# A change to a kernel

A Trainium2 kernel in raw Bass. Each change is traced through the code before it is run; then its result is given, and at the end why.

## The inputs

From the reference program:

~~~python
kernel_name = 'mk_prb_d1_jaxref_r8_3b51a7'
_drawn_inputs = setup_inputs
def setup_inputs(seed: int=0):
    np.random.seed(seed)
    _w = jnp.asarray
    def _L0_attn_setup():
        import jax, jax.numpy as jnp
        import numpy as np
        B, S, D, H = (2, 256, 256, 16)
        HD = D // H
        key = jax.random.key(seed)
        ks = jax.random.split(key, 5)
        scale = 0.02
        return {'hidden_states': jax.random.normal(ks[0], (B, S, D), dtype=jnp.float32), 'Wqkv_w': jax.random.normal(ks[1], (3 * D, D), dtype=jnp.float32) * scale, 'Wqkv_b': jax.random.normal(ks[2], (3 * D,), dtype=jnp.float32) * scale, 'out_w': jax.random.normal(ks[3], (D, D), dtype=jnp.float32) * scale, 'out_b': jax.random.normal(ks[4], (D,), dtype=jnp.float32) * scale}
    _L0_attn_in = _L0_attn_setup()
    def _L0_ffn_setup():
        import jax, jax.numpy as jnp
        import numpy as np
        CAP_FACTOR = 1.25
        MIN_CAPACITY = 4
        def _capacity(num_tokens, num_experts):
            cap = int(np.floor(CAP_FACTOR * num_tokens / num_experts))
            cap += cap % 2
            return max(cap, MIN_CAPACITY)
        key = jax.random.key(seed)
        k1, k2, k3, k4 = jax.random.split(key, 4)
        B, S, H, I, E = (4, 256, 256, 1024, 8)
        inputs = jax.random.normal(k1, (B, S, H), dtype=jnp.float32)
        gate_weight = jax.random.normal(k2, (E, H), dtype=jnp.float32) * np.sqrt(0.1 / H)
        wi = jax.random.normal(k3, (E, H, I), dtype=jnp.float32) * np.sqrt(0.1 / H)
        wo = jax.random.normal(k4, (E, I, H), dtype=jnp.float32) * np.sqrt(0.1 / I)
        return {'inputs': inputs, 'gate_weight': gate_weight, 'wi': wi, 'wo': wo}
    _L0_ffn_in = _L0_ffn_setup()
    _d = {'L0_attn_hidden_states': _L0_attn_in['hidden_states'], 'L0_attn_Wqkv_w': _L0_attn_in['Wqkv_w'], 'L0_attn_Wqkv_b': _L0_attn_in['Wqkv_b'], 'L0_attn_out_w': _L0_attn_in['out_w'], 'L0_attn_out_b': _L0_attn_in['out_b'], 'L0_ffn_gate_weight': _L0_ffn_in['gate_weight'], 'L0_ffn_wi': _L0_ffn_in['wi'], 'L0_ffn_wo': _L0_ffn_in['wo']}
    _x0 = _d['L0_attn_hidden_states']
    _d['L0_attn_hidden_states'] = jax.random.normal(jax.random.fold_in(jax.random.key(seed), 1), (4, 512, 256), dtype=_x0.dtype)
    del _x0
    return _d
def setup_inputs(seed=0):
    import zlib
    import numpy as np
    out = dict(_drawn_inputs(seed))
    spreads = {}
    factors = {'L0_attn_Wqkv_w': 8.0,
     'L0_attn_Wqkv_b': 7.451,
     'L0_attn_out_w': 5.837,
     'L0_attn_out_b': 12.34,
     'L0_ffn_gate_weight': 5.624,
     'L0_ffn_wi': 5.288,
     'L0_ffn_wo': 5.146}
    for name, (base, spread) in spreads.items():
        noise = np.random.default_rng([zlib.crc32(name.encode()), seed]).standard_normal(out[name].shape)
        drawn = base * np.exp(spread * noise) if base else spread * noise
        out[name] = jnp.asarray(drawn.astype(out[name].dtype))
    for name, factor in factors.items():
        out[name] = (out[name] * factor).astype(out[name].dtype)
    return out
~~~

## The kernel

This version passes the check below. Parts that the changes do not touch are left out, as marked.

~~~python
from contextlib import ExitStack
import concourse.bass as bass
from concourse import mybir
F32 = mybir.dt.float32
F32R = mybir.dt.float32r
BF16 = mybir.dt.bfloat16
I32 = mybir.dt.int32
ALU = mybir.AluOpType
ACT = mybir.ActivationFunctionType
AX_X = mybir.AxisListType.X
P = 128
Q_TERMS = (0, 0, 1, 1, 0, 2)
# ... lines 13 to 15 left out
def after(index, limit):
    return index > limit if isinstance(index, int) else True
def transformer_block(nc, x_in, wqkv_in, bqkv_in, wo_in, bo_in, gate_in, wi_in, wout_in, out):
    B, S, D = x_in.shape
    T = B * S
    NT = T // P
    TB = S // P
    KT = D // P
    H = 16
    HD = D // H
    E, _, FF = wi_in.shape
    CAP = int(1.25 * T / E)
    CAP += CAP % 2
    FT = FF // P
    HALF = FT // 2
    SLOTS = E * CAP
    EPS = 1e-5
    SCALE = float(HD) ** -0.5
    NTERM = len(Q_TERMS)
    MAX_ROW = NTERM * HD
    ROWS = MAX_ROW + 2
    HG = 4
    GROUPS = B * H // HG
    PAIRS = GROUPS // 2
    GPB = H // HG
# ... lines 41 to 46 stand in the diff
    with ctx:
        def sem(name):
            return ctx.enter_context(nc.semaphore(name))
        base = (nc.sbuf_base + 31) // 32 * 32
        ARENA = 206 * 1024
        ctx.enter_context(nc.sbuf_tensor("arena", [P, ARENA // 4], F32))
        cursor = [0]
        def place(name, shape, dtype, at=None):
            size = 2 if dtype == BF16 else 4
            for n in shape[1:]:
                size *= n
            size = (size + 31) // 32 * 32
            offset = cursor[0] if at is None else at
            tensor = nc.alloc_sbuf_tensor_at(name, shape, dtype, offset=base + offset)
            if at is None:
                cursor[0] += size
                assert cursor[0] <= ARENA, (name, cursor[0])
            return tensor, offset + size
        def new(name, shape, dtype):
            return place(name, shape, dtype)[0]
        acc = new("acc", [P, NT, D], F32)
        xn = new("xn", [P, NT, D], F32)
# ... lines 69 to 72 left out
        stack = new("stack", [P, 4 * STACK], BF16)
        xT_h, at = place("xT_h", [P, B, KT, S], F32R, r_stack)
        xT_l, at = place("xT_l", [P, B, KT, S], F32R, at)
        r_second = r_stack + 4 * STACK
        wi_h, at = place("wi_h", [P, KT, FF], F32R, r_second)
        wi_l, at = place("wi_l", [P, KT, FF], F32R, at)
        wo_h, at = place("wo_h", [P, FT, D], F32R, at)
        wo_l, at = place("wo_l", [P, FT, D], F32R, at)
        assert at == r_second + 4 * STACK
# ... lines 82 to 96 stand in the diff
        ctxT_h, at = place("ctxT_h", [P, S], F32R, at)
        ctxT_l, at = place("ctxT_l", [P, S], F32R, at)
        vslot, at = place("vslot", [P, 2, TB, HG, 32], F32, at)
        mrow, at = place("mrow", [32, 2, P], BF16, at)
        negm, at = place("negm", [P, 2, HG * TB], F32, at)
        mpart, at = place("mpart", [P, 2, 2, HG * TB], BF16, at)
        rsum, at = place("rsum", [P, 2, TB, HG], F32, at)
# ... lines 104 to 107 left out
        xd = new("xd", [P, 3, D], F32)
        gate_rows = place("gate_rows", [E, D], F32, cursor[0])[0]
        xdT_h = new("xdT_h", [P, KT, CAP], F32R)
        xdT_l = new("xdT_l", [P, KT, CAP], F32R)
        wo_rows = place("wo_rows", [P, KT, D], F32, cursor[0])[0]
        g32 = new("g32", [P, 2, CAP], F32)
        r_yT = cursor[0]
        yT = new("yT", [P, KT, CAP], F32)
# ... lines 116 to 122 stand in the diff
        bvb, at = place("bvb", [P, KT, P], F32, r_rows)
        bvb_h, at = place("bvb_h", [P, KT, P], F32R, at)
        bvb_l, at = place("bvb_l", [P, KT, P], F32R, at)
        assert at <= cursor[0]
        ident = new("ident", [P, P], F32)
# ... lines 128 to 133 stand in the diff
        stats = new("stats", [P, TB, 6], F32)
        mv = new("mv", [P, B, TB, 2], F32)
        vare = new("vare", [P, B, TB], F32)
        rstd = new("rstd", [P, B, TB], F32)
        descend = new("descend", [P, E], F32)
        starts = new("starts", [P, E], F32)
        onehb = new("onehb", [P, NT, E], BF16)
        c_a = new("c_a", [P, NT], F32)
        c_b = new("c_b", [P, NT], F32)
        c_c = new("c_c", [P, NT], F32)
        c_d = new("c_d", [P, NT], F32)
        keep = new("keep", [P, NT], F32)
        weight = new("weight", [P, NT], F32)
        dump_i = new("dump_i", [P, NT], I32)
        dump = new("dump", [P, NT], F32)
        to_slot = new("to_slot", [P, NT], I32)
        from_slot = new("from_slot", [P, NT], I32)
        y_tok = xn
        ps = ctx.enter_context(nc.psum_tensor("ps", [P, 8, 512], F32))
        parts_d = nc.dram_tensor("parts_scratch", [B, 2, 3, D, S], BF16).ap()
        xd_d = nc.dram_tensor("slots_scratch", [SLOTS + T, D], F32).ap()
        yd_d = nc.dram_tensor("expert_rows_scratch", [SLOTS, D], F32).ap()
        d_x = [sem(f"d_x{b}") for b in range(B)]
        d_w, d_small, d_zero = sem("d_w"), sem("d_small"), sem("d_zero")
        s_const, s_pool = sem("s_const"), sem("s_pool")
        s_ln, s_var, s_root, s_xn = sem("s_ln"), sem("s_var"), sem("s_root"), sem("s_xn")
# ... lines 160 to 171 stand in the diff
        s_yhalf = sem("s_yhalf")
        d_xd, s_xdT, s_xdh, s_xdl = sem("d_xd"), sem("s_xdT"), sem("s_xdh"), sem("s_xdl")
# ... lines 174 to 180 stand in the diff
        d_mrow = [sem("d_mrow0"), sem("d_mrow1")]
        s_st, s_exp, s_pv, s_po = sem("s_st"), sem("s_exp"), sem("s_pv"), sem("s_po")
        s_pt, s_rs, s_ctx = sem("s_pt"), sem("s_rs"), sem("s_ctx")
        s_cT, s_cTh, s_cTl = sem("s_cT"), sem("s_cTh"), sem("s_cTl")
        s_op, s_acc, d_out = sem("s_op"), sem("s_acc"), sem("d_out")
# ... lines 186 to 194 left out
        N_QK = B * QK_TILES
        def stack_at(pair, is_k):
            p4 = pair % 4
            return p4 * 2 * HG * S + (p4 // 2) * STACK + (STACK if is_k else 0)
        def wait_used(eng, k, e):
            if k < 2:
                eng.wait_ge(s_h, FT * e + HALF * (k + 1))
# ... lines 202 to 208 stand in the diff
            for b in range(B):
                sp.dma_start(acc[:, b * TB:(b + 1) * TB, :], x_tiles[b]).then_inc(d_x[b], 16)
            def load_piece(k, e):
                if after(e, 0):
                    sp.wait_ge(w_lo[k], e)
                if k < 2:
                    src = wi_flat[:, bass.ds(e * KT, KT), (k % 2) * HALF * P:(k % 2 + 1) * HALF * P]
                else:
# ... lines 217 to 224 stand in the diff
            def store_rows(e):
                sp.wait_ge(s_yr, 2 * e + 2)
# ... lines 227 to 241 stand in the diff
            def expert(e):
                if before(e, E - 2):
                    load_rows(e + 2)
                if after(e, 0):
                    store_rows(e - 1)
# ... lines 247 to 255 left out
            expert(E - 2)
            def load_stack(b):
                for which, terms in enumerate((Q_TERMS, K_TERMS)):
                    for r, part in enumerate(terms):
                        at = (b % 2) * 2 * STACK + which * STACK
# ... lines 261 to 268 stand in the diff
            wait_used(sp, 3, E - 1)
            sp.wait_ge(d_stack, 16 * STACK_LOADS)
            load_stack(1)
            def load_max(g, hg):
                sp.wait_ge(s_mev, g + 1)
                at = (g // GPB % 2) * 2 * STACK + hg * HG * S
                for r in range(2):
                    dst = stack[MAX_ROW + r:MAX_ROW + r + 1, at:at + HG * S].rearrange("r (c t) -> r c t", t=P)
                    sp.dma_start(dst, mrow[16 * r:16 * r + 16, g % 2, :]).then_inc(d_mrow[g % 2], 16)
            load_max(0, 0)
            for b in range(B):
                for hg in range(GPB):
# ... lines 281 to 283 left out
                    if hg == 3 and b + 2 < B:
                        sp.wait_ge(s_exp, 16 * GPB * (b + 1) + 2)
                        sp.wait_ge(d_stack, 16 * STACK_LOADS * (b + 2))
                        load_stack(b + 2)
                    if hg == 2 and b > 0:
                        sp.wait_ge(s_acc, GPB * b + 2)
                        sp.dma_start(out_tiles[b - 1], acc[:, (b - 1) * TB:b * TB, :]).then_inc(d_out, 16)
            sp.wait_ge(s_acc, GPB * B + 2)
            sp.dma_start(out_tiles[B - 1], acc[:, (B - 1) * TB:, :]).then_inc(d_out, 16)
            sp.wait_ge(d_out, 16 * B)
        @block.gpsimd
        def _(pool):
            pool.memset(ident[:], 0.0).then_inc(s_pool, 1)
            pool.memset(identb[:], 0.0).then_inc(s_pool, 1)
            pool.memset(earlier[:], 1.0).then_inc(s_pool, 1)
            pool.wait_ge(s_pool, 3)
            for m in (ident, identb):
                pool.affine_select(out=m[:], in_=m[:], compare_op=ALU.not_equal, fill=1.0, base=0,
                                   pattern=[[-1, P]], channel_multiplier=1).then_inc(s_const, 1)
            pool.affine_select(out=earlier[:], in_=earlier[:], compare_op=ALU.is_gt, fill=0.0, base=0,
# ... lines 304 to 317 stand in the diff
            for kt in range(KT):
                pool.tensor_scalar(bvb[:, kt, :], bvb[:, kt, :], b_cols[:, QK_TILES + kt:QK_TILES + kt + 1], None, ALU.mult).then_inc(s_bvb, 1)
            pool.wait_ge(s_bvb, KT)
            pool.tensor_copy(bvb_h[:], bvb[:]).then_inc(s_bvb, 1)
# ... lines 322 to 328 stand in the diff
            def split_low(k, e):
# ... lines 330 to 341 stand in the diff
                    split_low(2, e + 1)
            with pool.Fori(0, E - 1) as e:
                expert(e)
            expert(E - 1)
            pool.wait_ge(s_bias, 1)
            for b in range(B):
                t0 = b * TB
                pool.tensor_tensor(acc[:, t0:t0 + TB, :], acc[:, t0:t0 + TB, :],
                                   bias[:, :].unsqueeze(1).to_broadcast([P, TB, D]), ALU.add).then_inc(s_xb, 1)
            pool.wait_ge(s_qk, N_QK)
# ... lines 352 to 355 left out
            def copy_v(pair, u):
                g = 2 * pair + u
                if after(g, 1):
                    pool.wait_ge(s_pv, TB * g - TB)
                src = vg[:, bass.ds(pair // 2 * TB, TB), bass.ds(pair % 2 * 2 * HG * HD + u * HG * HD, HG * HD)]
                pool.tensor_copy(vslot[:, u, :, :, 0:HD], src.rearrange("p t (j c) -> p t j c", j=HG)
                                 ).then_inc(s_vslot, 1)
# ... lines 363 to 368 stand in the diff
                                        in_offset=bass.IndirectOffsetOnAxis(ap=from_slot[:, t:t + 1], axis=0)
                                        ).then_inc(d_gather, 16)
            pool.wait_ge(d_gather, 16 * NT)
            pool.wait_ge(s_xb, B)
            for b in range(B):
                tiles = slice(b * TB, (b + 1) * TB)
                pool.tensor_tensor(y_tok[:, tiles, :], y_tok[:, tiles, :],
                                   weight[:, tiles].unsqueeze(2).to_broadcast([P, TB, D]), ALU.mult).then_inc(s_wy, 1)
                pool.wait_ge(s_wy, b + 1)
                pool.tensor_tensor(acc[:, tiles, :], acc[:, tiles, :], y_tok[:, tiles, :], ALU.add).then_inc(s_comb, 1)
# ... lines 379 to 382 left out
        def _(act):
# ... lines 384 to 387 left out
            act.dma_start(bias[:], bo_in.rearrange("(a d) -> a d", a=1).to_broadcast([P, D])).then_inc(d_small, 16)
# ... lines 389 to 400 left out
            for n, (dst, src) in enumerate(weight_banks()):
                act.wait_ge(s_wT, n + 1)
                act.activation(dst, src, ACT.Copy).then_inc(s_wTh, 1)
            def split_high(k, e):
                act.wait_ge(d_raw[k], 16 * e + 16)
                if after(e, 0):
                    wait_used(act, k, e - 1)
                act.activation(piece(k, wi_h, wo_h), piece(k, raw_wi, raw_wo), ACT.Copy).then_inc(w_hi[k], 1)
            for b in range(B):
# ... lines 410 to 416 stand in the diff
            act.wait_ge(s_route, 2)
            act.activation(t_b[:], t_a[:], ACT.Exp).then_inc(s_exp8, 1)
# ... lines 419 to 435 stand in the diff
                if after(e, 0):
                    wait_used(act, 1, e - 1)
                act.activation(xdT_h[:], ps[:, 4:6, 0:CAP], ACT.Copy).then_inc(s_xdh, 1)
            def gelu(e, i):
                n = FT * e + i
# ... lines 441 to 443 left out
                act.activation(g32[:, i % 2, :], ps[:, i % 2, 0:CAP], ACT.Gelu).then_inc(s_gelu, 1)
            def expert(e):
# ... lines 446 to 458 left out
                act.activation(yT[:], ps[:, 2:4, 0:CAP], ACT.Copy).then_inc(s_yT, 1)
# ... lines 460 to 464 left out
            def turn_max(g, u):
                act.wait_ge(s_mT, g + 1)
                act.activation(mrow[:, u, :], ps[0:32, 7, 0:P // 2].bitcast(BF16), ACT.Copy).then_inc(s_mev, 1)
            def take_out(g, u):
# ... lines 469 to 471 left out
                act.activation(poT[:, u, :], ps[:, 6, :], ACT.Copy).then_inc(s_po, 1)
            def context_high(q):
                act.wait_ge(s_cT, q + 1)
                act.activation(ctxT_h[:], ps[:, 7, :], ACT.Copy).then_inc(s_cTh, 1)
# ... lines 476 to 506 left out
        def _(dve):
            ln, route = [0], [0]
            def chain(counter, semaphore, instruction):
                instruction.then_inc(semaphore, 1)
                counter[0] += 1
                dve.wait_ge(semaphore, counter[0])
            def statistics(b):
                dve.wait_ge(d_x[b], 16)
                for t in range(TB):
                    last = dve.bn_stats(stats[:, t, :], acc[:, b * TB + t, :])
                chain(ln, s_ln, last)
                for t in range(TB):
                    last = dve.bn_aggr(mv[:, b, t, :], stats[:, t, :])
                chain(ln, s_ln, last)
                dve.tensor_scalar(vare[:, b, :], mv[:, b, :, 1], EPS, None, ALU.add).then_inc(s_var, 1)
            def normalise_tokens(b):
                dve.wait_ge(s_root, b + 1)
                chain(ln, s_ln, dve.reciprocal(rstd[:, b, :], vare[:, b, :]))
                for t in range(TB):
                    last = dve.tensor_scalar(xn[:, b * TB + t, :], acc[:, b * TB + t, :], mv[:, b, t, 0:1],
                                             rstd[:, b, t:t + 1], ALU.subtract, ALU.mult)
                last.then_inc(s_xn, 1)
            def weight_banks():
                for kt in range(KT):
                    yield wT_l[:, kt, 0:512], ps[:, 2 + kt, :], wT_h[:, kt, 0:512]
# ... lines 532 to 537 stand in the diff
            for n, (dst, src, high) in enumerate(weight_banks()):
                dve.wait_ge(s_wTh, n + 1)
                dve.tensor_tensor(dst, src, high.bitcast(F32), ALU.subtract).then_inc(s_wTl, 1)
            for b in range(B):
                if b + 2 < B:
                    statistics(b + 2)
# ... lines 544 to 551 stand in the diff
            def per_tile(column):
                return column[:].unsqueeze(2).to_broadcast([P, NT, E])
# ... lines 554 to 612 stand in the diff
                                  ).then_inc(s_xdl, 1)
            def rows_back(e):
                dve.wait_ge(s_yb, e + 1)
                if after(e, 0):
                    dve.wait_ge(d_y, 32 * e)
                dve.tensor_copy(y_rows[:, 0:2, :], ps[:, 6, :].rearrange("p (t d) -> p t d", d=D)).then_inc(s_yr, 1)
                dve.tensor_copy(y_rows[0:CAP - 2 * P, 2, :], ps[0:CAP - 2 * P, 7, 0:D]).then_inc(s_yr, 1)
            def expert(e):
# ... lines 621 to 633 left out
                if before(e, E - 1):
                    split_low(1, e + 1)
                    rows_low(e + 1)
            rows_low(0)
            expert(0)
            with dve.Fori(1, E - 1) as e:
# ... lines 640 to 649 stand in the diff
                col = c // 2 * TB + c % 2 * 2
                dve.tensor_reduce(negm[:, u, col:col + 2], ps[:, 2 * (c % 2):2 * (c % 2) + 2, :], AX_X, ALU.max,
                                  negate=True).then_inc(s_red, 1)
            def split_max(g, u):
                dve.wait_ge(s_red, 8 * g + 8)
                if after(g, 1):
# ... lines 656 to 660 left out
            def normalise(g, u):
                dve.wait_ge(s_pt, g + 1)
                rows = ps[:, 7, :].rearrange("p (i j c) -> p i j c", i=TB, j=HG)
                dve.reciprocal(rsum[:, u], rows[:, :, :, HD]).then_inc(s_rs, 1)
                dve.wait_ge(s_rs, g + 1)
                dst = ctx_sb[:, :, u * HG * HD:(u + 1) * HG * HD].rearrange("p i (j c) -> p i j c", j=HG)
                dve.tensor_tensor(dst, rows[:, :, :, 0:HD], rsum[:, u].unsqueeze(3).to_broadcast([P, TB, HG, HD]),
                                  ALU.mult).then_inc(s_ctx, 1)
            def context_low(q):
                dve.wait_ge(s_cTh, q + 1)
                dve.tensor_tensor(ctxT_l[:], ps[:, 7, :], ctxT_h[:].bitcast(F32), ALU.subtract).then_inc(s_cTl, 1)
# ... lines 672 to 699 left out
            dve.wait_ge(s_comb, B)
# ... lines 701 to 710 left out
        def _(pe):
            pe.wait_ge(s_const, 4)
            pe.wait_ge(d_w, 16 * LOADS_W)
            def turn(dst, src, identity):
                return pe.transpose(dst, src, identity)
# ... lines 716 to 720 left out
            for kt in range(KT):
                k = slice(kt * P, (kt + 1) * P)
                for m in range(4):
                    last = turn(ps[:, 2 + kt, m * P:(m + 1) * P], w_rows[:, m, k], ident[:])
                last.then_inc(s_wT, 1)
            for kt in range(KT):
                k = slice(kt * P, (kt + 1) * P)
                for m in range(2):
                    turn(ps[:, 4 + kt, m * P:(m + 1) * P], w_rows[:, 4 + m, k], ident[:])
                turn(ps[:, 4 + kt, 2 * P:2 * P + E], gate_rows[:, k], ident[0:E, 0:E]).then_inc(s_wT, 1)
            for kt in range(KT):
                for m in range(KT):
                    last = turn(ps[:, 6, kt * D + m * P:kt * D + (m + 1) * P], wo_rows[:, m, kt * P:(kt + 1) * P], ident[:])
            last.then_inc(s_wT, 1)
# ... lines 735 to 751 stand in the diff
                    if t >= 2:
                        pe.wait_ge(s_vg, t - 1)
                    for kt in range(KT):
                        col = slice(i * P, (i + 1) * P)
                        last = product(ps[:, 2 + t % 2, 0:VG], (xT_h[:, b, kt, col], xT_l[:, b, kt, col]),
                                       (wT_h[:, kt, 2 * D:], wT_l[:, kt, 2 * D:]), kt == 0, kt == KT - 1)
                    last.then_inc(s_v, 1)
            pe.wait_ge(s_bvb, KT + 2)
            for kt in range(KT):
# ... lines 761 to 777 stand in the diff
                                   (xT_h[:, b, kt, :], xT_l[:, b, kt, :]), kt == 0, kt == KT - 1)
                last.then_inc(s_qk, 1)
            def turn_rows(e):
                pe.wait_ge(d_xd, 32 * e + 32)
                if after(e, 0):
                    pe.wait_ge(s_xdl, e)
                for kt in range(KT):
                    for r, (at, rows) in enumerate(ROW_TILES):
                        last = turn(ps[:, 4 + kt, at:at + rows], xd[0:rows, r, kt * P:(kt + 1) * P], ident[0:rows, 0:rows])
                last.then_inc(s_xdT, 1)
            def turn_back(e):
                pe.wait_ge(s_yT, e + 1)
                if after(e, 0):
                    pe.wait_ge(s_yr, 2 * e)
                for r, (at, rows) in enumerate(ROW_TILES):
                    for kt in range(KT):
                        to = r % 2 * D + kt * P
                        last = turn(ps[0:rows, 6 + r // 2, to:to + P], yT[:, kt, at:at + rows], ident[:])
                last.then_inc(s_yb, 1)
            def expert(e):
                for i in range(FT):
# ... lines 799 to 805 left out
                    for kt in range(KT):
                        col = slice(i * P, (i + 1) * P)
                        last = product(ps[:, i % 2, 0:CAP], (wi_h[:, kt, col], wi_l[:, kt, col]),
                                       (xdT_h[:, kt, :], xdT_l[:, kt, :]), kt == 0, kt == KT - 1)
                    last.then_inc(s_h, 1)
# ... lines 811 to 816 left out
                for i in range(FT):
# ... lines 818 to 820 left out
                    for m in range(KT):
                        col = slice(m * P, (m + 1) * P)
                        last = product(ps[:, 2 + m, 0:CAP], (wo_h[:, i, col], wo_l[:, i, col]),
                                       (gh[:, i, :], gl[:, i, :]), i == 0, i == FT - 1)
                    if i == HALF - 1:
                        last.then_inc(s_yhalf, 1)
                last.then_inc(s_y, 1)
            pe.wait_ge(s_qkf, N_QK)
            pe.wait_ge(s_vg, NT)
# ... lines 830 to 840 left out
            def max_scores(p, u, c):
# ... lines 842 to 845 left out
                for i in range(2):
                    col = at + (c % 2 * 2 + i) * P
                    last = pe.matmul(ps[:, 2 * (c % 2) + i, :], stack[0:MAX_ROW, bass.ds(stack_at(p, False) + col, P)],
# ... lines 849 to 860 left out
            def weigh(g, u, st):
# ... lines 862 to 866 left out
                for j in range(HG):
                    last = pe.matmul(ps[32 * j:32 * j + 32, 6, :], vslot[:, u, st, j, :], probs[:, st, j, :],
                                     start=(st == 0), stop=(st == TB - 1))
                last.then_inc(s_pv, 1)
            def turn_out(g, u):
                pe.wait_ge(s_po, g + 1)
                for i in range(TB):
                    last = turn(ps[:, 7, i * P:(i + 1) * P], poT[:, u, i * P:(i + 1) * P], ident[:])
                last.then_inc(s_pt, 1)
            def turn_context(q):
                pe.wait_ge(s_ctx, 2 * q + 2)
                for i in range(TB):
                    last = turn(ps[:, 7, i * P:(i + 1) * P], ctx_sb[:, i, :], ident[:])
                last.then_inc(s_cT, 1)
            def project(q, half):
                rows = bass.ds(q % 2 * D, D)
                for i in range(2):
                    col = slice((2 * half + i) * P, (2 * half + i + 1) * P)
                    last = product(ps[:, 7, i * D:(i + 1) * D], (ctxT_h[:, col], ctxT_l[:, col]),
                                   (woT_hf[:, rows], woT_lf[:, rows]), True, True)
                last.then_inc(s_op, 1)
            def group(p, u):
                g = 2 * p + u
                more = before(p, PAIRS - 1)
                if more and u == 0:
                    pe.wait_ge(d_stack, 16 * STACK_LOADS * ((p + 1) // 2 + 1))
                pe.wait_ge(d_mrow[u], 32 * p + 32)
                for st in range(TB):
# ... lines 895 to 922 left out
                    if st == 3 and u == 1 and after(p, 0):
                        pe.wait_ge(s_ctx, g)
                        project(p - 1, 1)
            pe.wait_ge(d_stack, 16 * STACK_LOADS)
            for u in range(2):
                for c in range(8):
# ... lines 929 to 935 stand in the diff
                group(p, 0)
                group(p, 1)
            group(PAIRS - 1, 0)
            group(PAIRS - 1, 1)
            weigh(GROUPS - 1, 1, TB - 1)
# ... lines 941 to 966 left out
~~~

## The check

Each version is built for the chip and then run in the instruction-level simulator with its race detector on. The run must end, and the outputs must be finite and agree with the reference within bounds. A version can fail by a data race, a semaphore race, a deadlock, NaN or inf, wrong values, a read of memory that it has not written, or a refusal by the build. The simulator fills memory that was never written with NaN and refuses most reads of bytes that still belong to an earlier tile.

## Change 1, to the kernel above

~~~diff
--- before.py
+++ after.py
@@ -41,6 +41,8 @@
     ROW_TILES = [(r, min(P, CAP - r)) for r in range(0, CAP, P)]
     VG = D + E
     QK_TILES = 2 * KT
+    RING = 3
+    XT_BANKS = (0, 4)
     STACK = H * S
     assert S == 4 * P and D == 2 * P and FT == 8 and len(ROW_TILES) == 3 and GPB == 4 and HG * HD * 2 == P
     ctx = ExitStack()
@@ -82,15 +84,15 @@
         r_probs = cursor[0]
         gh, at = place("gh", [P, FT, CAP], F32R, r_probs)
         gl, at = place("gl", [P, FT, CAP], F32R, at)
-        qkf, at = place("qkf", [P, 2, S], F32, at)
         qkr, at = place("qkr", [P, 2, S], F32, at)
-        parts, at = place("parts", [P, 2, 3, S], BF16, at)
+        parts, at = place("parts", [P, RING, 3, S], BF16, at)
         cursor[0] = at
         probs, end = place("probs", [P, TB, HG, S], F32, r_probs)
         assert end <= cursor[0]
         r_weights = cursor[0]
         wT_h = new("wT_h", [P, KT, 2 * D + VG], F32R)
         wT_l = new("wT_l", [P, KT, 2 * D + VG], F32R)
+        qkf = place("qkf", [P, 2, S], F32, cursor[0])[0]
         w_rows = new("w_rows", [P, 3 * KT, D], F32)
         poT, at = place("poT", [P, 2, S], F32, r_weights)
         ctx_sb, at = place("ctx_sb", [P, TB, P], F32, at)
@@ -116,7 +118,6 @@
         t_a, at = place("t_a", [P, NT, E], F32, r_yT)
         t_b, at = place("t_b", [P, NT, E], F32, at)
         t_c, at = place("t_c", [P, NT, E], F32, at)
-        oneh, at = place("oneh", [P, NT, E], F32, at)
         assert at <= cursor[0]
         r_rows = cursor[0]
         y_rows = new("y_rows", [P, 3, D], F32)
@@ -128,6 +129,12 @@
         identb = new("identb", [P, P], BF16)
         earlier = new("earlier", [P, P], BF16)
         onesb = new("onesb", [P, P], BF16)
+        tiles_before = new("tiles_before", [P, NT * E], BF16)
+        countsb = new("countsb", [P, P], BF16)
+        m_i = place("m_i", [P, NT * E], I32, r_probs)[0]
+        m_low = place("m_low", [P, NT * E], I32, r_probs + 4 * NT * E)[0]
+        m_same = place("m_same", [P, NT * E], F32, r_probs + 8 * NT * E)[0]
+        m_later = place("m_later", [P, NT * E], F32, r_probs + 12 * NT * E)[0]
         b_rows = new("b_rows", [3 * KT, P], F32)
         b_cols = new("b_cols", [P, 3 * KT], F32)
         bias = new("bias", [P, D], F32)
@@ -160,12 +167,13 @@
         s_wT, s_wTh, s_wTl = sem("s_wT"), sem("s_wTh"), sem("s_wTl")
         s_xT, s_xTh, s_xTl = sem("s_xT"), sem("s_xTh"), sem("s_xTl")
         s_v, s_vg = sem("s_v"), sem("s_vg")
+        s_mask, s_count, s_countb = sem("s_mask"), sem("s_count"), sem("s_countb")
         s_route, s_exp8, s_oneh, s_rank = sem("s_route"), sem("s_exp8"), sem("s_oneh"), sem("s_rank")
         s_index = sem("s_index")
         d_scatter = sem("d_scatter")
         s_bvb, s_bvp, s_bias, s_xb = sem("s_bvb"), sem("s_bvp"), sem("s_bias"), sem("s_xb")
         s_qk, s_qkf, s_hi, s_r, s_mid, s_lo = (sem(n) for n in ("s_qk", "s_qkf", "s_hi", "s_r", "s_mid", "s_lo"))
-        d_parts = [sem("d_parts0"), sem("d_parts1")]
+        d_parts = [sem(f"d_parts{n}") for n in range(RING)]
         d_raw = [sem(f"d_raw{k}") for k in range(4)]
         w_hi = [sem(f"w_hi{k}") for k in range(4)]
         w_lo = [sem(f"w_lo{k}") for k in range(4)]
@@ -174,7 +182,7 @@
         s_h, s_gelu, s_gh, s_gl = sem("s_h"), sem("s_gelu"), sem("s_gh"), sem("s_gl")
         s_y, s_yT, s_yb, s_yr, d_y = sem("s_y"), sem("s_yT"), sem("s_yb"), sem("s_yr"), sem("d_y")
         d_gather, s_wy, s_comb = sem("d_gather"), sem("s_wy"), sem("s_comb")
-        s_ones, d_stack = sem("s_ones"), sem("d_stack")
+        d_stack = sem("d_stack")
         s_vz, s_vslot = sem("s_vz"), sem("s_vslot")
         s_smax, s_red, s_mhi, s_msplit = sem("s_smax"), sem("s_red"), sem("s_mhi"), sem("s_msplit")
         s_mT, s_mev = sem("s_mT"), sem("s_mev")
@@ -202,7 +210,7 @@
             else:
                 eng.wait_ge(s_yhalf if k == 2 else s_y, e + 1)
         LOADS_W, LOADS_SMALL = 4, 1
-        STACK_LOADS = 2 * NTERM
+        STACK_LOADS = 2 * NTERM + 1
         block = ctx.enter_context(nc.Block())
         @block.sync
         def _(sp):
@@ -217,8 +225,7 @@
                     src = wout_flat[:, bass.ds(e * FT + (k % 2) * HALF, HALF), :]
                 sp.dma_start(piece(k, raw_wi, raw_wo), src).then_inc(d_raw[k], 16)
             def load_rows(e):
-                if after(e, 0):
-                    sp.wait_ge(s_xdT, e)
+                sp.wait_ge(s_xdT, e)
                 sp.dma_start(xd[:, 0:2, :], xd_d[bass.ds(e * CAP, 2 * P), :].rearrange("(t p) d -> p t d", p=P)
                              ).then_inc(d_xd, 16)
                 sp.dma_start(xd[0:CAP - 2 * P, 2, :], xd_d[bass.ds(e * CAP + 2 * P, CAP - 2 * P), :]).then_inc(d_xd, 16)
@@ -227,15 +234,14 @@
                 sp.dma_start(yd_d[bass.ds(e * CAP, 2 * P), :].rearrange("(t p) d -> p t d", p=P), y_rows[:, 0:2, :]
                              ).then_inc(d_y, 16)
                 sp.dma_start(yd_d[bass.ds(e * CAP + 2 * P, CAP - 2 * P), :], y_rows[0:CAP - 2 * P, 2, :]).then_inc(d_y, 16)
+            sp.wait_ge(d_x[B - 1], 16)
             for k in (0, 1, 2, 3):
                 load_piece(k, 0)
             for n in range(N_QK):
                 b, m = divmod(n, QK_TILES)
                 sp.wait_ge(s_lo, n + 1)
                 dst = parts_d[b, m // KT].rearrange("c (m p) s -> p c m s", p=P)[:, :, m % KT, :]
-                sp.dma_start(dst, parts[:, n % 2, :, :]).then_inc(d_parts[n % 2], 16)
-            sp.wait_ge(d_scatter, 16 * NT)
-            load_rows(0)
+                sp.dma_start(dst, parts[:, n % RING, :, :]).then_inc(d_parts[n % RING], 16)
             load_piece(0, 1)
             load_piece(1, 1)
             load_rows(1)
@@ -261,8 +267,11 @@
                         dst = stack[r * HD:(r + 1) * HD, at:at + STACK].rearrange("p (h s) -> p h s", s=S)
                         src = parts_d[b, which, part].rearrange("(h d) s -> d h s", d=HD)
                         sp.dma_start(dst, src).then_inc(d_stack, 16)
-            for n in range(2):
-                sp.wait_ge(d_parts[n], 16 * (N_QK // 2))
+                at = (b % 2) * 2 * STACK + STACK
+                sp.dma_start(stack[MAX_ROW:ROWS, at:at + STACK].rearrange("r (n c) -> r n c", c=P),
+                             onesb[0:2, :].unsqueeze(1).to_broadcast([2, STACK // P, P])).then_inc(d_stack, 16)
+            for n in range(RING):
+                sp.wait_ge(d_parts[n], 16 * ((N_QK - n + RING - 1) // RING))
             load_stack(0)
             expert(E - 1)
             store_rows(E - 1)
@@ -304,14 +313,16 @@
                                pattern=[[1, P]], channel_multiplier=-1).then_inc(s_const, 1)
             pool.memset(onesb[:], 1.0).then_inc(s_const, 1)
             pool.memset(zeros[:], 0.0).then_inc(s_pool, 1)
+            for e in range(E):
+                pool.memset(descend[:, e:e + 1], float(E - e)).then_inc(s_const, 1)
+                pool.memset(starts[:, e:e + 1], float(e * CAP)).then_inc(s_const, 1)
+            pool.iota(m_i[:], [[1, NT * E]], base=0, channel_multiplier=-1).then_inc(s_const, 1)
+            pool.iota(dump_i[:], [[P, NT]], base=SLOTS, channel_multiplier=1).then_inc(s_const, 1)
             pool.wait_ge(s_pool, 4)
+            pool.wait_ge(d_x[B - 1], 16)
             per = SLOTS // P
             pool.dma_start(xd_d[0:SLOTS, :].rearrange("(p r) d -> p r d", r=per),
                            zeros[:, :].unsqueeze(1).to_broadcast([P, per, D])).then_inc(d_zero, 16)
-            for e in range(E):
-                pool.memset(descend[:, e:e + 1], float(E - e)).then_inc(s_const, 1)
-                pool.memset(starts[:, e:e + 1], float(e * CAP)).then_inc(s_const, 1)
-            pool.iota(dump_i[:], [[P, NT]], base=SLOTS, channel_multiplier=1).then_inc(s_const, 1)
             pool.wait_ge(s_wTh, 6)
             pool.memset(bvb[:], 1.0).then_inc(s_pool, 1)
             pool.wait_ge(s_pool, 5)
@@ -322,7 +333,7 @@
             pool.wait_ge(s_bvb, KT + 1)
             pool.tensor_tensor(bvb_l[:], bvb[:], bvb_h[:].bitcast(F32), ALU.subtract).then_inc(s_bvb, 1)
             pool.wait_ge(d_zero, 16)
-            pool.wait_ge(s_index, 2)
+            pool.wait_ge(s_index, 1)
             for t in range(NT):
                 pool.indirect_dma_start(out=xd_d, out_offset=bass.IndirectOffsetOnAxis(ap=to_slot[:, t:t + 1], axis=0),
                                         in_=xn[:, t, :], in_offset=None).then_inc(d_scatter, 16)
@@ -330,12 +341,10 @@
                 pool.wait_ge(w_hi[k], e + 1)
                 pool.tensor_tensor(piece(k, wi_l, wo_l), piece(k, raw_wi, raw_wo), piece(k, wi_h, wo_h).bitcast(F32),
                                    ALU.subtract).then_inc(w_lo[k], 1)
-            for n in range(N_QK):
-                pool.wait_ge(s_mid, n + 1)
-                pool.tensor_tensor(parts[:, n % 2, 2, :], qkr[:, n % 2, :], parts[:, n % 2, 1, :], ALU.subtract
-                                   ).then_inc(s_lo, 1)
-                if n == 8:
-                    split_low(2, 0)
+            pool.wait_ge(d_scatter, 16 * NT)
+            pool.dma_start(xd[:, 0:2, :], xd_d[0:2 * P, :].rearrange("(t p) d -> p t d", p=P)).then_inc(d_xd, 16)
+            pool.dma_start(xd[0:CAP - 2 * P, 2, :], xd_d[2 * P:CAP, :]).then_inc(d_xd, 16)
+            split_low(2, 0)
             def expert(e):
                 split_low(3, e)
                 if before(e, E - 1):
@@ -363,6 +372,7 @@
             pool.wait_ge(s_vz, 2)
             copy_v(0, 0)
             copy_v(0, 1)
+            pool.wait_ge(s_index, 3)
             pool.wait_ge(d_y, 32 * E)
             for t in range(NT):
                 pool.indirect_dma_start(out=y_tok[:, t, :], out_offset=None, in_=yd_d,
@@ -410,7 +420,7 @@
                 if b + 2 < B:
                     root(b + 2)
                 act.wait_ge(s_xT, b + 1)
-                act.activation(xT_h[:, b, :, :], ps[:, 0:2, :], ACT.Copy).then_inc(s_xTh, 1)
+                act.activation(xT_h[:, b, :, :], ps[:, XT_BANKS[b % 2]:XT_BANKS[b % 2] + 2, :], ACT.Copy).then_inc(s_xTh, 1)
                 for t in range(b * TB, (b + 1) * TB):
                     act.wait_ge(s_v, t + 1)
                     act.activation(vg[:, t, :], ps[:, 2 + t % 2, 0:VG], ACT.Copy).then_inc(s_vg, 1)
@@ -419,17 +429,22 @@
             act.wait_ge(s_wTh, 6)
             def middle_part(n):
                 act.wait_ge(s_r, n + 1)
-                act.activation(parts[:, n % 2, 1, :], qkr[:, n % 2, :], ACT.Copy).then_inc(s_mid, 1)
+                act.activation(parts[:, n % RING, 1, :], qkr[:, n % 2, :], ACT.Copy).then_inc(s_mid, 1)
             for n in range(N_QK):
                 act.wait_ge(s_qk, n + 1)
                 if n >= 2:
                     act.wait_ge(s_r, n - 1)
+                if n % 2:
+                    if n >= RING:
+                        act.wait_ge(d_parts[n % RING], 16 * (n // RING))
+                    act.activation(parts[:, n % RING, 0, :], ps[:, 4 + n % 2, :], ACT.Identity,
+                                   bias=b_cols[:, n % QK_TILES:n % QK_TILES + 1]).then_inc(s_hi, 1)
                 act.activation(qkf[:, n % 2, :], ps[:, 4 + n % 2, :], ACT.Identity,
                                bias=b_cols[:, n % QK_TILES:n % QK_TILES + 1]).then_inc(s_qkf, 1)
                 if n:
                     middle_part(n - 1)
-                if n in (4, 5, 6):
-                    split_high((0, 1, 2)[n - 4], 0)
+                if n in (10, 12, 14):
+                    split_high(n // 2 - 5, 0)
             middle_part(N_QK - 1)
             def rows_high(e):
                 act.wait_ge(s_xdT, e + 1)
@@ -532,6 +547,14 @@
                 for kt in range(KT):
                     yield wT_l[:, kt, 512:512 + VG], ps[:, 4 + kt, 0:VG], wT_h[:, kt, 512:512 + VG]
                 yield woT_l[:], ps[:, 6, :].rearrange("p (k d) -> p k d", k=KT), woT_h[:]
+            dve.wait_ge(s_const, 4 + 2 * E + 2)
+            dve.tensor_scalar(m_low[:], m_i[:], E - 1, None, ALU.bitwise_and).then_inc(s_mask, 1)
+            dve.tensor_scalar(m_later[:], m_i[:], 0.0, None, ALU.is_gt).then_inc(s_mask, 1)
+            dve.wait_ge(s_mask, 2)
+            dve.tensor_scalar(m_same[:], m_low[:], 0.0, None, ALU.is_equal).then_inc(s_mask, 1)
+            dve.tensor_copy(dump[:], dump_i[:]).then_inc(s_mask, 1)
+            dve.wait_ge(s_mask, 4)
+            dve.tensor_tensor(tiles_before[:], m_same[:], m_later[:], ALU.mult).then_inc(s_mask, 1)
             statistics(0)
             statistics(1)
             normalise_tokens(0)
@@ -544,8 +567,8 @@
                 if b + 1 < B:
                     normalise_tokens(b + 1)
                 dve.wait_ge(s_xTh, b + 1)
-                dve.tensor_tensor(xT_l[:, b, :, :], ps[:, 0:2, :], xT_h[:, b, :, :].bitcast(F32), ALU.subtract
-                                  ).then_inc(s_xTl, 1)
+                dve.tensor_tensor(xT_l[:, b, :, :], ps[:, XT_BANKS[b % 2]:XT_BANKS[b % 2] + 2, :],
+                                  xT_h[:, b, :, :].bitcast(F32), ALU.subtract).then_inc(s_xTl, 1)
             dve.wait_ge(s_bvp, 1)
             dve.wait_ge(d_small, 16 * LOADS_SMALL)
             dve.tensor_tensor(bias[:], ps[:, 7, 0:D], bias[:], ALU.add).then_inc(s_bias, 1)
@@ -554,59 +577,58 @@
             def per_expert(row):
                 return row[:, :].unsqueeze(1).to_broadcast([P, NT, E])
             dve.wait_ge(s_vg, NT)
-            dve.wait_ge(s_const, 4 + 2 * E + 1)
             logits = vg[:, :, D:D + E]
             chain(route, s_route, dve.tensor_reduce(c_a[:], logits, AX_X, ALU.max))
             chain(route, s_route, dve.tensor_tensor(t_a[:], logits, per_tile(c_a), ALU.subtract))
-            chain(route, s_route, dve.tensor_scalar(t_c[:], t_a[:], 0.0, None, ALU.is_equal))
-            chain(route, s_route, dve.tensor_tensor(t_c[:], t_c[:], per_expert(descend), ALU.mult))
+            chain(route, s_route, dve.scalar_tensor_tensor(out=t_c[:], in0=t_a[:], scalar=0.0, in1=per_expert(descend),
+                                                           op0=ALU.is_equal, op1=ALU.mult))
             chain(route, s_route, dve.tensor_reduce(c_b[:], t_c[:], AX_X, ALU.max))
-            chain(route, s_route, dve.tensor_tensor(oneh[:], t_c[:], per_tile(c_b), ALU.is_equal))
-            dve.tensor_copy(onehb[:], oneh[:]).then_inc(s_oneh, 1)
-            dve.wait_ge(s_exp8, 1)
-            chain(route, s_route, dve.tensor_reduce(c_a[:], t_b[:], AX_X, ALU.add))
-            chain(route, s_route, dve.reciprocal(weight[:], c_a[:]))
+            dve.tensor_tensor(onehb[:], t_c[:], per_tile(c_b), ALU.is_equal).then_inc(s_oneh, 1)
+            dve.wait_ge(s_count, 1)
+            dve.tensor_copy(countsb[:], ps[:, 6, 256:256 + P]).then_inc(s_countb, 1)
+            chain(route, s_route, dve.tensor_tensor(t_c[:], onehb[:], per_expert(starts), ALU.mult))
+            chain(route, s_route, dve.tensor_reduce(c_c[:], t_c[:], AX_X, ALU.add))
             dve.wait_ge(s_rank, 1)
-            within = ps[:, 6, 0:NT * E].rearrange("p (t e) -> p t e", e=E)
-            counts = ps[:, 6, 256:256 + NT * E].rearrange("p (t e) -> p t e", e=E)
-            chain(route, s_route, dve.memset(t_a[:, 0:1, :], 0.0))
-            chain(route, s_route, dve.tensor_copy(t_a[:, 1:NT, :], counts[:, 0:NT - 1, :]))
-            src, dst = t_a, t_b
-            for step in (1, 2, 4, 8):
-                chain(route, s_route, dve.tensor_copy(dst[:, 0:step, :], src[:, 0:step, :]))
-                chain(route, s_route, dve.tensor_tensor(dst[:, step:NT, :], src[:, step:NT, :],
-                                                        src[:, 0:NT - step, :], ALU.add))
-                src, dst = dst, src
-            chain(route, s_route, dve.tensor_tensor(dst[:], within, src[:], ALU.add))
-            chain(route, s_route, dve.tensor_tensor(dst[:], dst[:], oneh[:], ALU.mult))
-            chain(route, s_route, dve.tensor_reduce(c_b[:], dst[:], AX_X, ALU.add))
-            chain(route, s_route, dve.tensor_tensor(t_c[:], oneh[:], per_expert(starts), ALU.mult))
-            chain(route, s_route, dve.tensor_reduce(c_c[:], t_c[:], AX_X, ALU.add))
-            chain(route, s_route, dve.tensor_scalar(keep[:], c_b[:], float(CAP), None, ALU.is_lt))
+            ranks = ps[:, 6, 0:NT * E].rearrange("p (t e) -> p t e", e=E)
+            chain(route, s_route, dve.tensor_tensor(t_c[:], ranks, onehb[:], ALU.mult))
+            chain(route, s_route, dve.tensor_reduce(c_b[:], t_c[:], AX_X, ALU.add))
             chain(route, s_route, dve.tensor_tensor(c_c[:], c_c[:], c_b[:], ALU.add))
-            chain(route, s_route, dve.tensor_copy(dump[:], dump_i[:]))
             chain(route, s_route, dve.tensor_tensor(c_d[:], c_c[:], dump[:], ALU.subtract))
-            chain(route, s_route, dve.tensor_tensor(c_d[:], c_d[:], keep[:], ALU.mult))
-            chain(route, s_route, dve.tensor_tensor(c_d[:], c_d[:], dump[:], ALU.add))
-            dve.tensor_copy(to_slot[:], c_d[:]).then_inc(s_index, 1)
-            chain(route, s_route, dve.tensor_tensor(c_a[:], c_c[:], keep[:], ALU.mult))
-            dve.tensor_copy(from_slot[:], c_a[:]).then_inc(s_index, 1)
-            chain(route, s_route, dve.tensor_tensor(weight[:], weight[:], keep[:], ALU.mult))
+            chain(route, s_route, dve.scalar_tensor_tensor(out=c_d[:], in0=c_b[:], scalar=float(CAP), in1=c_d[:],
+                                                           op0=ALU.is_lt, op1=ALU.mult))
+            dve.tensor_tensor(to_slot[:], c_d[:], dump[:], ALU.add).then_inc(s_index, 1)
+            def weights_of_tokens():
+                chain(route, s_route, dve.tensor_scalar(keep[:], c_b[:], float(CAP), None, ALU.is_lt))
+                dve.tensor_tensor(from_slot[:], c_c[:], keep[:], ALU.mult).then_inc(s_index, 1)
+                dve.wait_ge(s_exp8, 1)
+                chain(route, s_route, dve.tensor_reduce(c_a[:], t_b[:], AX_X, ALU.add))
+                chain(route, s_route, dve.reciprocal(weight[:], c_a[:]))
+                dve.tensor_tensor(weight[:], weight[:], keep[:], ALU.mult).then_inc(s_index, 1)
             def split_low(k, e):
                 dve.wait_ge(w_hi[k], e + 1)
                 dve.tensor_tensor(piece(k, wi_l, wo_l), piece(k, raw_wi, raw_wo), piece(k, wi_h, wo_h).bitcast(F32),
                                   ALU.subtract).then_inc(w_lo[k], 1)
+            def low_part(n):
+                dve.wait_ge(s_mid, n + 1)
+                dve.tensor_tensor(parts[:, n % RING, 2, :], qkr[:, n % 2, :], parts[:, n % RING, 1, :], ALU.subtract
+                                  ).then_inc(s_lo, 1)
             for n in range(N_QK):
                 dve.wait_ge(s_qkf, n + 1)
+                if n % 2 == 0:
+                    if n >= RING:
+                        dve.wait_ge(d_parts[n % RING], 16 * (n // RING))
+                    dve.tensor_copy(parts[:, n % RING, 0, :], qkf[:, n % 2, :]).then_inc(s_hi, 1)
+                dve.wait_ge(s_hi, n + 1)
                 if n >= 2:
-                    dve.wait_ge(d_parts[n % 2], 16 * (n // 2))
                     dve.wait_ge(s_lo, n - 1)
-                dve.tensor_copy(parts[:, n % 2, 0, :], qkf[:, n % 2, :]).then_inc(s_hi, 1)
-                dve.wait_ge(s_hi, n + 1)
-                dve.tensor_tensor(qkr[:, n % 2, :], qkf[:, n % 2, :], parts[:, n % 2, 0, :], ALU.subtract
+                dve.tensor_tensor(qkr[:, n % 2, :], qkf[:, n % 2, :], parts[:, n % RING, 0, :], ALU.subtract
                                   ).then_inc(s_r, 1)
-                if n in (6, 7):
-                    split_low(n - 6, 0)
+                if n:
+                    low_part(n - 1)
+                if n in (12, 14):
+                    split_low(n // 2 - 6, 0)
+            low_part(N_QK - 1)
+            weights_of_tokens()
             def rows_low(e):
                 dve.wait_ge(s_xdh, e + 1)
                 dve.tensor_tensor(xdT_l[:], ps[:, 4:6, 0:CAP], xdT_h[:].bitcast(F32), ALU.subtract
@@ -640,10 +662,6 @@
                 expert(e)
             expert(E - 1)
             rows_back(E - 1)
-            wait_used(dve, 3, E - 1)
-            for buf in range(2):
-                at = buf * 2 * STACK + STACK
-                dve.memset(stack[MAX_ROW:ROWS, at:at + STACK], 1.0).then_inc(s_ones, 1)
             dve.sem_inc(s_acc, 2)
             def reduce_max(g, u, c):
                 dve.wait_ge(s_smax, 8 * g + c + 1)
@@ -735,17 +753,18 @@
             turn(ps[:, 7, 0:3 * KT], b_rows[:], ident[0:3 * KT, 0:3 * KT]).then_inc(s_wT, 1)
             def turn_tokens(b):
                 pe.wait_ge(s_xn, b + 1)
-                if b:
-                    pe.wait_ge(s_xTl, b)
+                if b >= 2:
+                    pe.wait_ge(s_xTl, b - 1)
                 for kt in range(KT):
                     for t in range(TB):
-                        last = turn(ps[:, kt, t * P:(t + 1) * P], xn[:, b * TB + t, kt * P:(kt + 1) * P], ident[:])
+                        last = turn(ps[:, XT_BANKS[b % 2] + kt, t * P:(t + 1) * P], xn[:, b * TB + t, kt * P:(kt + 1) * P], ident[:])
                 last.then_inc(s_xT, 1)
             turn_tokens(0)
             pe.wait_ge(s_wTl, 5)
+            turn_tokens(1)
             for b in range(B):
                 pe.wait_ge(s_xTl, b + 1)
-                if b + 1 < B:
+                if b and b + 1 < B:
                     turn_tokens(b + 1)
                 for i in range(TB):
                     t = b * TB + i
@@ -761,17 +780,25 @@
                 last = product(ps[:, 7, 0:D], (bvb_h[:, kt, :], bvb_l[:, kt, :]),
                                (woT_h[:, kt, :], woT_l[:, kt, :]), kt == 0, kt == KT - 1)
             last.then_inc(s_bvp, 1)
+            hot = onehb[:].rearrange("p t e -> p (t e)")
+            def count():
+                pe.wait_ge(s_oneh, 1)
+                pe.matmul(ps[:, 6, 256:256 + P], hot, onesb[:], start=True, stop=True).then_inc(s_count, 1)
             def rank():
-                pe.wait_ge(s_oneh, 1)
-                rows = onehb[:].rearrange("p t e -> p (t e)")
-                pe.matmul(ps[:, 6, 0:NT * E], earlier[:], rows, start=True, stop=True)
-                pe.matmul(ps[:, 6, 256:256 + NT * E], onesb[:], rows, start=True, stop=True).then_inc(s_rank, 1)
+                pe.wait_ge(s_countb, 1)
+                pe.wait_ge(s_mask, 5)
+                pe.matmul(ps[:, 6, 0:NT * E], earlier[:], hot, start=True, stop=False)
+                pe.matmul(ps[:, 6, 0:NT * E], countsb[:], tiles_before[:], start=False, stop=True).then_inc(s_rank, 1)
             for n in range(N_QK):
                 b, m = divmod(n, QK_TILES)
+                if n == 1:
+                    count()
                 if n == 2:
                     rank()
                 if n >= 2:
                     pe.wait_ge(s_qkf, n - 1)
+                elif n == 0:
+                    pe.wait_ge(s_xTl, B)
                 for kt in range(KT):
                     col = slice(m * P, (m + 1) * P)
                     last = product(ps[:, 4 + n % 2, :], (wT_h[:, kt, col], wT_l[:, kt, col]),
@@ -929,7 +956,6 @@
                     max_scores(0, u, c)
                     if u == 1 and c == 3:
                         turn_max(0, 0)
-            pe.wait_ge(s_ones, 2)
             group(0, 0)
             group(0, 1)
             with pe.Fori(1, PAIRS - 1) as p:
~~~

### Trace

1. Hunks in order.
   - Constants: RING = 3, XT_BANKS (0, 4).
   - Space: `qkf` moves over `w_rows`, `parts` grows to three slots, and `oneh` goes. `tiles_before`, `countsb` and four `m_*` tiles at `r_probs` arrive.
   - Semaphores: `s_mask`, `s_count`, `s_countb` and three `d_parts` are added; `s_ones` goes; STACK_LOADS becomes 13.
   - SP: `load_rows` waits unconditionally, its row 0 call moves to Pool, the ring index changes, and the ones rows arrive by DMA.
   - Pool: the `dump_i` iota moves earlier, the `m_i` iota and a `d_x` wait are added, `s_index` 1 is awaited, the low parts are dropped, and the first `xd` load is added.
   - ACT: alternating xT banks, odd high parts, later `split_high`.
   - DVE: masks, shorter routing, even high parts, low parts, late weights; the ones memset goes.
   - PE: alternating xT banks, `count`, a two-matmul `rank`.

2. Space. CAP = 320, so `gh` and `gl` take 20480 bytes. Then `qkr` takes 4096 and `parts` 3*3*512*2 = 9216, giving 33792. `probs` needs 32768 and fits. The old sum was 34816, so 1024 bytes are saved and the two new bf16 tiles cost 512.

3. `qkf` and its new neighbours. `wT_h` and `wT_l` take 12416 bytes, so `qkf` spans 12416 to 16512 from `r_weights`, inside `w_rows` (6144 bytes). PE reads `w_rows` before any `s_qk`, and `qkf` is written after `s_qk`.
   `vslot` spans 10240 to 14336 and overlaps `qkf`. Could Pool touch it while DVE still reads `qkf`? Pool first passes `expert(E - 1)`, whose `split_low(3, e)` needs `w_hi[3]`. That ACT split waits for PE's `s_y`, and PE's experts need `s_xdl` from DVE, issued after its QK loop. Ordered.

4. Masks. `m_i` holds f - p; the low three bits are zero for one expert and a positive value means a later tile. DVE's `s_const` wait is 4+16+2 = 22, and Pool increments 2+1+1+16+1+1 = 22. The `m_*` bytes belong to `gh`, written first by the experts.

5. Ranks. `count` gives out[(t,e), n] = tokens of tile t at expert e, at most 128, exact in bf16. `rank` adds `countsb` times `tiles_before` to the within-tile rank, with start=True then False on the same columns of bank 6. The start clears the bits of that bank, but `countsb` was taken first under `s_countb`. Values are right.

6. xT banks. `turn_tokens(1)` writes banks 4 and 5 after `pe.wait_ge(s_wTl, 5)`. For b = 2 it waits `s_xTl` 1, for b = 3 it waits 2, matching two buffers. The first QK product in bank 4 waits `s_xTl` B. `s_xn` 2 comes from DVE's b = 0 trip before its `s_xTh` wait, so nothing cycles.

7. Ring counts. A write to slot n%3 waits 16*(n//3): n = 3 waits 16, n = 15 waits 80. The final waits are 96, 80, 80 for 6, 5, 5 transfers. Those close.

8. `s_hi`, which now has two incrementing engines. ACT, for odd n: `act.activation(parts[:, n % RING, 0, :], ...).then_inc(s_hi, 1)`. DVE, for even n: `dve.tensor_copy(parts[:, n % RING, 0, :], qkf[:, n % 2, :]).then_inc(s_hi, 1)`. DVE then waits `dve.wait_ge(s_hi, n + 1)`. Can the wrong one meet the wait?
   - n = 0: DVE's target is 1, meant to be its own copy.
   - ACT n = 1 waits only `s_qk` 2. The `n >= 2` wait on `s_r` does not apply, nor does `d_parts`.
   - PE reaches product 1 after `count()`, which needs only `s_oneh`. DVE issues `s_oneh` in the middle of routing, long before its QK loop.
   - After product 1, PE's `rank` needs `s_countb`, and DVE still has several chained operations ahead. ACT can therefore raise `s_hi` to 1 before DVE copies part 0.
   So the wait for 1 can be met by ACT's increment, while DVE's copy of slot 0 is still in flight.

9. Does another line order it? `dve.wait_ge(s_qkf, 1)` concerns ACT's first trip only. DVE program order is no substitute: the Trainium skill's VectorE page says the DRAIN does not make a same-engine read after write safe without a semaphore. The subtract reads `parts[:, 0, 0, :]` just written by the copy, so the passed wait leaves it unprotected.

10. A middle trip. At n = 2 DVE needs `s_hi` 3. ACT n = 3 waits `s_r` 2 (part 1's remainder), `s_qk` 4 and `d_parts[0]` 16, none of which involves DVE's copy of part 2. The value 3 may again come from either engine. The same holds up to n = 14, where ACT n = 15 waits `s_r` 14 only for part 13.

11. Other shared semaphores. `d_xd` gets 32 from Pool's queue, then SP's `load_rows(1)` waits `s_xdT` 1, which follows PE's wait for 32; ordered. `s_index` and `s_mask` have one engine each.

12. Remaining places. ACT splits at n = 10, 12, 14 feed DVE at 12 and 14 and Pool after its loads; no cycle. `t_b` is read late, but `yT` over it is written only after expert work that needs DVE. The ones rows are covered by 13 loads per batch and PE's `d_stack` waits. The `bitwise_and` runs on int32 SBUF tiles on DVE, and the broadcast DMA source repeats only on the source side.

13. Weighing. Space, banks, masks and ring counts close. The fault is `s_hi`: increments by ACT and DVE are unordered, and DVE's wait for n + 1 on even n can be met by either, from n = 0 on. The unprotected read of `parts` is its consequence, so a data race report is the nearest alternative. The forecast is a semaphore race on `s_hi`.

Verdict before the run: it fails with a semaphore race (chance of passing: 8 in 100).

### Result

The version failed with a semaphore race.

~~~text
SemaphoreRace: DVE (I-1459) waits for semaphore $136 s_hi >= 1, which can be met by Activation (I-714) (incremented it to 1) and also by DVE (I-1457) (incremented it to 2): on hardware the wait may pass after either.
~~~

## Trying a fix

Step 8 of the trace found it: I-714 is ACT's part 0 write for n = 1, I-1457 DVE's copy for n = 0, and I-1459 DVE's wait for `s_hi` >= 1. The repair can let each wait count one producer only, so the odd parts get their own semaphore.

~~~diff
--- before.py
+++ after.py
@@ -174,4 +174,5 @@
         s_bvb, s_bvp, s_bias, s_xb = sem("s_bvb"), sem("s_bvp"), sem("s_bias"), sem("s_xb")
         s_qk, s_qkf, s_hi, s_r, s_mid, s_lo = (sem(n) for n in ("s_qk", "s_qkf", "s_hi", "s_r", "s_mid", "s_lo"))
+        s_hi_odd = sem("s_hi_odd")
         d_parts = [sem(f"d_parts{n}") for n in range(RING)]
         d_raw = [sem(f"d_raw{k}") for k in range(4)]
@@ -439,5 +440,5 @@
                         act.wait_ge(d_parts[n % RING], 16 * (n // RING))
                     act.activation(parts[:, n % RING, 0, :], ps[:, 4 + n % 2, :], ACT.Identity,
-                                   bias=b_cols[:, n % QK_TILES:n % QK_TILES + 1]).then_inc(s_hi, 1)
+                                   bias=b_cols[:, n % QK_TILES:n % QK_TILES + 1]).then_inc(s_hi_odd, 1)
                 act.activation(qkf[:, n % 2, :], ps[:, 4 + n % 2, :], ACT.Identity,
                                bias=b_cols[:, n % QK_TILES:n % QK_TILES + 1]).then_inc(s_qkf, 1)
@@ -619,5 +620,5 @@
                         dve.wait_ge(d_parts[n % RING], 16 * (n // RING))
                     dve.tensor_copy(parts[:, n % RING, 0, :], qkf[:, n % 2, :]).then_inc(s_hi, 1)
-                dve.wait_ge(s_hi, n + 1)
+                dve.wait_ge(s_hi_odd if n % 2 else s_hi, n // 2 + 1)
                 if n >= 2:
                     dve.wait_ge(s_lo, n - 1)
~~~

With DVE alone on `s_hi` and ACT alone on `s_hi_odd`, trip n is increment n // 2 + 1 of its own semaphore, so each subtract waits for the write it reads. The last waits are for 8 on both, after eight increments each. One more semaphore is needed, and the change also drops `s_ones`. The remaining risk is a second fault that this one hid, in the moved tiles or left-out lines; the printed orderings of the ring and the banks appear to close. Chance of passing: 77 in 100.

The patched version stopped with an error in the simulator.

~~~text
RuntimeError: Attempt to update semaphore #157 d_xd but it's being used by a software dma
~~~

### A second try, on top of the first

The run shows the first fault gone: no race on `s_hi` is reported, and another fault that it hid now stops the simulator. The message says that semaphore 157, `d_xd`, is updated while a software DMA uses it. Change 1 put the loads of row block 0 on Pool, both with `.then_inc(d_xd, 16)`; a Pool DMA is a software one. `load_rows(1)` and later blocks stay on SP, as hardware DMAs, with the same increments. So one semaphore serves both kinds. Step 11 looked at their order alone, and the order does not help. A repair can give Pool's two loads their own semaphore, which reaches 32, while block e on SP then completes at 32 * e. Moving block 0 back to SP would undo the change's aim.

~~~diff
--- before.py
+++ after.py
@@ -181,4 +181,5 @@
         s_yhalf = sem("s_yhalf")
         d_xd, s_xdT, s_xdh, s_xdl = sem("d_xd"), sem("s_xdT"), sem("s_xdh"), sem("s_xdl")
+        d_xd0 = sem("d_xd0")
         s_h, s_gelu, s_gh, s_gl = sem("s_h"), sem("s_gelu"), sem("s_gh"), sem("s_gl")
         s_y, s_yT, s_yb, s_yr, d_y = sem("s_y"), sem("s_yT"), sem("s_yb"), sem("s_yr"), sem("d_y")
@@ -344,6 +345,6 @@
                                    ALU.subtract).then_inc(w_lo[k], 1)
             pool.wait_ge(d_scatter, 16 * NT)
-            pool.dma_start(xd[:, 0:2, :], xd_d[0:2 * P, :].rearrange("(t p) d -> p t d", p=P)).then_inc(d_xd, 16)
-            pool.dma_start(xd[0:CAP - 2 * P, 2, :], xd_d[2 * P:CAP, :]).then_inc(d_xd, 16)
+            pool.dma_start(xd[:, 0:2, :], xd_d[0:2 * P, :].rearrange("(t p) d -> p t d", p=P)).then_inc(d_xd0, 16)
+            pool.dma_start(xd[0:CAP - 2 * P, 2, :], xd_d[2 * P:CAP, :]).then_inc(d_xd0, 16)
             split_low(2, 0)
             def expert(e):
@@ -807,6 +808,7 @@
                 last.then_inc(s_qk, 1)
             def turn_rows(e):
-                pe.wait_ge(d_xd, 32 * e + 32)
+                pe.wait_ge(d_xd0, 32)
                 if after(e, 0):
+                    pe.wait_ge(d_xd, 32 * e)
                     pe.wait_ge(s_xdl, e)
                 for kt in range(KT):
~~~

Only Pool updates `d_xd0` and only SP updates `d_xd`. PE takes block 0 at 32 on the first; block e needs 32 * e on the second, since SP starts at block 1. SP's `s_xdT` wait still keeps block 1 from overwriting block 0 before PE has turned it. The risk is a left-out line that waits for `d_xd` with the old counts, which is unlikely, or a further fault in the expert and attention phases. Chance of passing: 80 in 100.

The patched version passed the check.

The run confirms both patches together: no race is reported, the simulator accepts `d_xd0` beside `d_xd`, and the left-out lines hold nothing that breaks the check. It does not test the `s_hi_odd` hunks alone, and the patched version was not run on a chip. Both faults are cured, and no part of the change or overlap is given up, since block 0 still loads from Pool. The cost is two more semaphores. The printed code shows no other place to mend.

## Why change 1 failed

The deciding rule comes from the first message: a wait must not be satisfiable by either of two unordered increments. An increment that the wait does not count is safe if it is ordered after the wait, or after the increments that the wait counts; ACT's was ordered after neither. Before the change, only DVE incremented `s_hi`.

A second rule comes from the next message: a semaphore that a software DMA is using must not be updated by another queue or engine, even when the updates are ordered. Before the change, SP issued every load that incremented `d_xd`, so the question did not arise.

A chip could be harmed by the first fault (not run): the next subtract reads the copied part, and the Trainium skill's VectorE page says DRAIN does not protect a same-engine read after write without a semaphore.

The trace in hindsight. The forecast was right for the first fault. Step 8 decided it, and step 9 showed why program order does not help. Recounted, the ring waits of 16 at n = 3 and 80 at n = 15, the final waits 96, 80, 80, the `s_const` total of 22, and 33792 bytes against 34816 all hold. Steps 3 and 12 lean partly on left-out expert lines. Step 1 is wrong to list three `d_parts` as added: there were two before, so one is new. Step 11 rightly found the `d_xd` loads ordered, but missed that a software and a hardware DMA may not share the semaphore. That was the second fault. The patched version's run reports nothing in the later trips of step 10, which now use separate counts.

To carry over. When work that increments one counting semaphore is divided between two engines, check for every wait whether the other engine's increment can arrive first; if nothing orders them, a count short of their total no longer identifies which write finished. When a DMA moves to Pool, give it a semaphore that no other queue updates, even where the order is sound.
